# A change to a kernel

A Trainium2 kernel in Tile. Each change is traced through the code before it is run; then its result is given, and at the end why.

## The inputs

The reference program's inputs, by name, type and shape:

~~~text
x: float32 [4, 128, 96, 96]
L0_conv_in_proj_w: float32 [512, 32]
L0_conv_in_proj_b: float32 [512]
L0_conv_dw_w: float32 [256, 1, 5]
L0_conv_ssm_in_w: float32 [32, 256]
L0_conv_ssm_delta_w: float32 [32, 256]
L0_conv_ssm_delta_b: float32 [32]
L0_conv_ssm_b_w: float32 [32, 256]
L0_conv_ssm_b_b: float32 [32]
L0_conv_ssm_c_w: float32 [32, 256]
L0_conv_ssm_c_b: float32 [32]
L0_conv_ssm_d: float32 [32]
L0_conv_ssm_out_w: float32 [256, 32]
L0_conv_mix_w: float32 [256, 64]
L0_conv_mix_b: float32 [256]
L0_conv_out_proj_w: float32 [128, 256]
L0_conv_out_proj_b: float32 [128]
L0_conv_fuse_w: float32 [128, 512]
L0_conv_fuse_b: float32 [128]
~~~

## The kernel

This version passes the check below.

~~~python
from contextlib import ExitStack
import concourse.bass as bass
import concourse.tile as tile
from concourse import mybir
from concourse._compat import with_exitstack
from concourse.masks import make_identity
F32 = mybir.dt.float32
I32 = mybir.dt.int32
AF = mybir.ActivationFunctionType
ALU = mybir.AluOpType
P = 128
B, DIM, HH, WW = 4, 128, 96, 96
L = HH * WW
HID, MH, K = 256, 32, 5
GN_GROUPS, GN_EPS = 32, 1e-5
DMIN, DMAX = 0.999, 0.9999
MID, HALF = 0.99945, 0.00044998
PAD = K // 2
R = 4
LN = 16
NS = HH // LN
N = LN * WW // R
M = WW // R
LAG = 6
UB = 8
NP = NS * R
TURN = (1, 2, 3, 0)
@with_exitstack
def conv_preact_kernel(
    ctx: ExitStack,
    tc: tile.TileContext,
    xr: bass.AP,
    xs: bass.AP,
    small: bass.AP,
    fuse: bass.AP,
    main: bass.AP,
    out: bass.AP,
):
    nc = tc.nc
    wp = ctx.enter_context(tc.tile_pool(name="weights", bufs=1))
    big = ctx.enter_context(tc.tile_pool(name="big", bufs=1))
    sp = ctx.enter_context(tc.tile_pool(name="stats", bufs=2))
    ps = ctx.enter_context(tc.tile_pool(name="psum", bufs=1, space=bass.MemoryType.PSUM))
    dp = ctx.enter_context(tc.tile_pool(name="kept", bufs=1, space=bass.MemoryType.DRAM))
    acc = big.tile([P, R, HH, M], F32, name="acc")
    accf = acc.rearrange("p r h m -> p (r h m)")
    x_in = [big.tile([P, R, N + 1], F32, name=f"x_in{s}") for s in range(2)]
    phases = [
        (b, order, dirs)
        for b in range(B)
        for order, dirs in (("V", ((0, 2), (1, 3))), ("H", ((2, 0), (3, 1))))
    ]
    units = []
    for ph, (b, order, dirs) in enumerate(phases):
        for st in range(NS):
            for k, p in enumerate(TURN):
                for s in range(2):
                    units.append(
                        {
                            "b": b,
                            "order": order,
                            "lay": dirs[s][0],
                            "dir": dirs[s][1],
                            "st": st,
                            "step": ph * NS + st,
                            "p": p,
                            "s": s,
                            "end": k == R - 1,
                            "id": f"{ph}_{st}_{p}_{s}",
                        }
                    )
    NU = len(units)
    psum = ps.tile([P, 8, 512], F32, name="psum")
    SSM, TAPS, PROJ = 0, 0, (4, 5)
    FRONT = (7, 6, 2, 3)
    def bank(i):
        return psum[:, i, :]
    def mm(o, col, lhsT, rhs, start, stop):
        r = slice(32 * col, 32 * col + 32)
        nc.tensor.matmul(o[r, : rhs.shape[-1]], lhsT, rhs, start=start, stop=stop,
                         skip_group_check=True)
    gmeans = wp.tile([P, 2, P], F32, name="gmean")
    gmean = gmeans[:, 0, :]
    per = DIM // GN_GROUPS
    nc.gpsimd.memset(gmean, 1.0 / per)
    for base, step, mult in ((0, -per, 1), (per - 1, per, -1)):
        nc.gpsimd.affine_select(
            out=gmean,
            in_=gmean,
            compare_op=ALU.is_ge,
            fill=0.0,
            base=base,
            pattern=[[step, GN_GROUPS], [0, per]],
            channel_multiplier=mult,
        )
    for e in range(2):
        nc.gpsimd.tensor_copy(gmeans[:, 1, bass.ts(e, 64)], gmeans[:, 0, bass.ts(1 - e, 64)])
    gmask = wp.tile([P, 4], F32, name="gmask")
    nc.gpsimd.memset(gmask, 1.0)
    for base, step, mult in ((0, -MH, 1), (MH - 1, MH, -1)):
        nc.gpsimd.affine_select(
            out=gmask,
            in_=gmask,
            compare_op=ALU.is_ge,
            fill=0.0,
            base=base,
            pattern=[[step, 4]],
            channel_multiplier=mult,
        )
    SC = 384
    NSC = L // SC
    stats, free = {}, [FRONT[1]]
    def stats_of(b):
        if b not in stats:
            stats[b] = sp.tile([P, NSC, 6], F32, tag="bn", name=f"bn_{b}")
        return stats[b]
    def product(o, lhsT, rhs):
        for c in range(4):
            mm(o, c, lhsT[:, 32 * c : 32 * c + 32], rhs, True, True)
    def stats_first(b):
        mv = sp.tile([P, 2], F32, tag="mv", name=f"mv_{b}")
        nc.vector.bn_aggr(mv, stats[b].rearrange("p c s -> p (c s)"))
        yield
        pm = bank(free[0])
        product(pm[:, 0:1], gmean, mv[:, 0:1])
        mean = sp.tile([P, 1], F32, tag="mean", name=f"mean_{b}")
        nc.vector.tensor_copy(mean, pm[:, 0:1])
        dev = sp.tile([P, 1], F32, tag="dev", name=f"dev_{b}")
        nc.vector.tensor_sub(dev, mv[:, 0:1], mean)
        ex = sp.tile([P, 1], F32, tag="ex", name=f"ex_{b}")
        nc.vector.scalar_tensor_tensor(ex, dev, dev, mv[:, 1:2], ALU.mult, ALU.add)
        gm4 = sp.tile([P, 4], F32, tag="gm4", name=f"gm4_{b}")
        nc.vector.tensor_scalar_mul(gm4, gmask, mean)
        yield
        pv = bank(free[0])
        for e in range(2):
            product(pv[:, e : e + 1], gmeans[:, e, :], ex)
        var = sp.tile([P, 2], F32, tag="var", name=f"var_{b}")
        nc.vector.tensor_scalar_add(var, pv[:, 0:2], GN_EPS)
        inv = sp.tile([P, 2], F32, tag="inv", name=f"inv_{b}")
        std = sp.tile([P, 2], F32, tag="err", name="std")
        nc.scalar.activation(std, var, AF.Sqrt)
        nc.scalar.activation(first_table, std[:, 0:1], AF.Silu)
        nc.vector.reciprocal(inv, std)
        yield
        wns = sp.tile([P, 2, P], F32, tag="wn", name=f"wn_{b}")
        for e in range(2):
            nc.vector.tensor_scalar_mul(wns[:, e, :], w_in[:, e, :], inv[:, e : e + 1])
        wn = wns[:, 0, :]
        bn = sp.tile([P, 8], F32, tag="bnorm", name=f"bnorm_{b}")
        stats[b] = (wns, bn)
        yield
        pb = bank(free[0])
        product(pb[:, 0:4], wn, gm4)
        for g in range(4):
            for q in range(R):
                mm(pb[:, 4 + g : 5 + g], q, wn[0:32, 32 * g : 32 * g + 32], mean[0:32, :], True, True)
        nc.vector.tensor_sub(bn, b_in, pb[:, 0:8])
        nc.vector.tensor_scalar_mul(bn[:, 2:4], bn[:, 2:4], 0.5)
    def stats_finish(b):
        mv, mean, dev, ex, gm4, var, inv, err, wns, bn = (
            sp.tile([P] + shape, F32, tag=tag, name=f"{tag}_{b}")
            for tag, shape in (
                ("mv", [2]), ("mean", [1]), ("dev", [1]), ("ex", [1]), ("gm4", [4]), ("var", [2]),
                ("inv", [2]), ("err", [2]), ("wn", [2, P]), ("bnorm", [8]),
            )
        )
        wn, pm = wns[:, 0, :], bank(7)
        def newton():
            nc.gpsimd.tensor_mul(err, inv, inv)
            nc.gpsimd.tensor_mul(err, err, var)
            nc.gpsimd.tensor_scalar(err, err, -0.5, 1.5, ALU.mult, ALU.add)
            nc.gpsimd.tensor_mul(inv, inv, err)
        def gather():
            nc.vector.bn_aggr(mv, stats[b].rearrange("p c s -> p (c s)"))
        def means():
            product(pm[:, 0:1], gmean, mv[:, 0:1])
        def spreads():
            nc.vector.tensor_copy(mean, pm[:, 0:1])
            nc.gpsimd.tensor_sub(dev, mv[:, 0:1], mean)
            nc.gpsimd.tensor_mul(ex, dev, dev)
            nc.gpsimd.tensor_add(ex, ex, mv[:, 1:2])
            nc.gpsimd.tensor_scalar(gm4, gmask, mean, None, ALU.mult)
        def variances():
            for e in range(2):
                product(pm[:, e : e + 1], gmeans[:, e, :], ex)
        def guess():
            bits = inv.bitcast(I32)
            nc.vector.tensor_single_scalar(bits, var.bitcast(I32), 1, ALU.logical_shift_right)
            nc.vector.tensor_scalar(bits, bits, -1.0, float(0x5F3759DF), ALU.mult, ALU.add)
            newton()
        def scale_w():
            for e in range(2):
                nc.gpsimd.tensor_scalar(wns[:, e, :], w_in[:, e, :], inv[:, e : e + 1], None, ALU.mult)
        def biases():
            product(pm[:, 0:4], wn, gm4)
            for g in range(4):
                for q in range(R):
                    mm(pm[:, 4 + g : 5 + g], q, wn[0:32, 32 * g : 32 * g + 32], mean[0:32, :], True, True)
        def finish():
            nc.vector.tensor_sub(bn, b_in, pm[:, 0:8])
            nc.gpsimd.tensor_scalar(bn[:, 2:4], bn[:, 2:4], 0.5, None, ALU.mult)
            stats[b] = (wns, bn)
        return {
            (0, 0): gather,
            (1, 1): means,
            (1, 2): spreads,
            (2, 1): variances,
            (2, 2): lambda: nc.vector.tensor_scalar_add(var, pm[:, 0:2], GN_EPS),
            (3, 0): guess,
            (4, 0): newton,
            (5, 0): newton,
            (6, 0): scale_w,
            (7, 1): biases,
            (7, 2): finish,
        }
    def half(s):
        return slice(64 * s, 64 * s + 64)
    def fresh(step):
        return step * UB < NU and step % NS < NS // 2
    def load_front(step, s, r, q):
        if fresh(step):
            un = units[step * UB + s]
            nc.sync.dma_start(
                x_in[s][r, q, :], xs[un["b"], un["lay"], r, q, bass.ds(un["st"] * N, N + 1)]
            )
    def gate_at(un):
        return (un["p"] + PAD) % R, (un["p"] + PAD) // R
    def mirror(n):
        if n % NP < NP // 2:
            return None
        st, k = divmod(n % NP, R)
        return (NS - 1 - st) * R + TURN.index(R - 1 - TURN[k])
    def load_gate(i):
        if i < NU and mirror(i // 2) is None:
            un = units[i]
            q, _ = gate_at(un)
            nc.sync.dma_start(
                x_in[un["s"]][half(1 - un["s"]), q, :],
                xs[un["b"], un["lay"], half(1 - un["s"]), q, bass.ds(un["st"] * N, N + 1)],
            )
    def load(src, name, queue=nc.sync):
        t = wp.tile(list(src.shape), F32, tag=name, name=name)
        queue.dma_start(t, src)
        return t
    def load_x(chunks):
        for c, n in chunks:
            nc.sync.dma_start(accf[:, bass.ds(c * SC, n * SC)], xr[b0, :, bass.ds(c * SC, n * SC)])
            for e in range(c, c + n):
                nc.vector.bn_stats(stats_of(b0)[:, e, :], accf[:, bass.ts(e, SC)])
    rp = ctx.enter_context(tc.tile_pool(name="shared", bufs=1))
    def shared():
        return rp.tile([P, 16 * P], F32, tag="shared", name="shared")
    b0 = phases[0][0]
    mid = wp.tile([P, 1], F32, name="mid")
    nc.gpsimd.memset(mid, MID)
    first_table = wp.tile([P, 1], F32, name="first_table")
    nc.gpsimd.memset(first_table, 1.0)
    nc.scalar.activation(first_table, first_table, AF.Sqrt)
    w_small = load(small, "small", nc.scalar)
    load_x([(0, 1), (1, 1), (2, 1), (3, 2), (5, 2), (7, 3), (10, 4), (14, 4), (18, 4), (22, 2)])
    w_out_fuse = shared()
    nc.sync.dma_start(w_out_fuse[:, 0 : 2 * HID + 4 * P], fuse)
    w_main = load(main, "main")
    for s in range(2):
        load_front(0, s, half(s), slice(0, R))
    for i in range(UB):
        load_gate(i)
    w_dw = w_small[:, 0:64].rearrange("p (s g m) -> p s g m", s=2, g=4)
    b_in, w_tap, b_proj = w_small[:, 64:72], w_small[:, 72:77], w_small[:, 77:79]
    d_sb, b_mix, b_out, b_fuse = (w_small[:, a:b] for a, b in ((79, 80), (80, 82), (82, 83), (83, 84)))
    w_edge = w_small[:, 84:86]
    w_out = w_out_fuse[:, 0:HID]
    w_fuse = w_out_fuse[:, HID : HID + 4 * P].rearrange("p (d c) -> p d c", d=4)
    w_mix = w_out_fuse[:, HID + 4 * P : 2 * HID + 4 * P].rearrange("p (j c) -> p j c", j=2)
    w_of = w_out_fuse[:, 2 * HID + 4 * P :].rearrange("p (d j c) -> p d j c", d=4, j=2)
    w_in, w_proj = (
        w_main[:, bass.ts(e, HID)].rearrange("p (j c) -> p j c", j=2) for e in range(2)
    )
    w_so = w_main[:, bass.ts(2, HID)]
    def less_of(p):
        return 1 if p < 2 else 0
    def less_rows(s, p):
        low = 64 * ((less_of(p) + s + 1) % 2)
        return slice(low, low + 64)
    band = wp.tile([P, 2, R, 4, 32], F32, name="band")
    less = wp.tile([P, R, 4, 32], F32, name="less")
    w_fin = wp.tile([P, 4, 2, P], F32, name="w_fin")
    b_fin = wp.tile([P, 1], F32, name="b_fin")
    id32 = wp.tile([P, 32], F32, name="id32")
    ident = w_out_fuse[:, 2 * HID + 4 * P : 2 * HID + 5 * P]
    make_identity(nc, ident)
    for q in range(R):
        r = slice(32 * q, 32 * q + 32)
        nc.gpsimd.tensor_copy(id32[r, :], ident[r, r])
    for s in range(2):
        for p in range(R):
            for k in range(2):
                r, to = slice(0, P), band[:, s, p]
                if k == less_of(p):
                    r, to = less_rows(s, p), less[:, p]
                m = R * k - p + R - 1
                shape = [r.stop - r.start, 4, 32]
                nc.gpsimd.tensor_mul(
                    to[r],
                    id32[r].unsqueeze(1).broadcast_to(shape),
                    w_dw[r, s, :, m : m + 1].broadcast_to(shape),
                )
    nc.gpsimd.tensor_scalar_mul(b_proj[64:P, 0:1], b_proj[64:P, 0:1], 0.5)
    nc.gpsimd.tensor_scalar_mul(
        w_proj[:, :, 2 * MH : 3 * MH], w_proj[:, :, 2 * MH : 3 * MH], 0.5
    )
    wk = ctx.enter_context(tc.tile_pool(name="work", bufs=2))
    gates = [wk.tile([P, 2, 2, N], F32, tag=f"gate{e}", bufs=1, name=f"gate{e}") for e in range(2)]
    kept = [
        [dp.tile([P, 2, 2, N], F32, tag=f"kept{e}_{m}", name=f"kept{e}_{m}") for m in range(NP // 2)]
        for e in range(2)
    ]
    chunks = {}
    chunk_plan = {}
    for ph in range(0, 2 * B - 2, 2):
        singles = [ph * NP + t for t in range(NP) if t % R > 1]
        places = singles * 2
        if ph == 0:
            places = singles[2:] * 2 + [LAG - 1, NP - 4, NP - 3, NP - 2]
        for c, t in enumerate(sorted(places)):
            chunk_plan.setdefault(t, []).append((ph // 2 + 1, c))
    def chunks_of(t):
        return chunk_plan.get(t, [])
    def load_chunks(t):
        ahead = chunks_of(t - 1) + chunks_of(t) + chunks_of(t + 1)
        for b, c in ahead:
            if (b, c) not in loaded and len(chunks) < 3:
                loaded.add((b, c))
                chunks[b, c] = wk.tile([P, SC], F32, tag="xs", bufs=3, name=f"xs_{b}_{c}")
                nc.sync.dma_start(chunks[b, c], xr[b, :, bass.ts(c, SC)])
    loaded = set()
    def stats_chunks(t):
        for b, c in chunks_of(t):
            if (b, c) not in chunks:
                load_chunks(t)
            nc.vector.bn_stats(stats_of(b)[:, c, :], chunks.pop((b, c)))
    sils = {}
    kept_sil = [
        [dp.tile([P, 2, 2, N + 1], F32, tag=f"sil{e}_{g}", name=f"sil{e}_{g}") for g in range(R)]
        for e in range(2)
    ]
    def front(i, banks):
        for _ in front_parts(i, banks):
            pass
    def front_parts(i, banks, half=False):
        step, g = divmod(i, R)
        if step * UB >= NU:
            return
        st = step % NS
        if st in (NS // 2, NS // 2 + 1):
            sils[step] = sils[step - 1 - 2 * (st - NS // 2)]
        elif st == NS - 1 and g < 3:
            load_silu(step, (g + 1,))
        elif g == 0 and fresh(step):
            sils[step] = wk.tile([P, 2, 2, 4, N + 1], F32, tag="sil", name=f"sil_{step}")
        if fresh(step):
            yield from compute_front(step, g, banks, half)
        if st == 0:
            for j in range(2):
                edges(step, g, j, nc.gpsimd)
        after_front(step, g)
    def edges(step, g, j, engine):
        sil = sils[step]
        if j == 0:
            for s in range(2):
                engine.memset(sil[64 * s : 64 * s + 64, s, 0, g, 0:1], 0.0)
        elif g < 2:
            engine.memset(sil[:, :, 1, g, 0:1], 0.0)
    def after_front(step, g):
        if step % NS == NS - 2:
            for s in range(2):
                load_front(step + 2, s, half(s), slice(g, g + 1))
        elif step % NS < NS - 2:
            if g == R - 1:
                for s in range(2):
                    load_front(step + 1, s, slice(64 * s, 64 * s + 32), slice(0, R))
            for s in range(2):
                load_front(step + 1, s, slice(64 * s + 32, 64 * s + 64), slice(g, g + 1))
        if g == R - 1 and fresh(step):
            keep_lone(step)
        if step and step % NS == 0:
            keep_silu(step, g)
    def keep_silu(step, g):
        nc.sync.dma_start(kept_sil[step // NS % 2][g], sils[step][:, :, :, g, :])
    def load_silu(step, gs):
        if 0 in gs:
            sils[step] = wk.tile([P, 2, 2, 4, N + 1], F32, tag="sil", name=f"sil_{step}")
        for g in gs:
            nc.sync.dma_start(sils[step][:, :, :, g, :], kept_sil[step // NS % 2][g])
    def in_proj(step, g, s, j, bk):
        for c in range(4):
            in_proj_tile(step, g, s, j, bk, c)
    def in_proj_tile(step, g, s, j, bk, c):
        wn = stats[units[step * UB]["b"]][0]
        r = slice(64 * s + 32 * j, 64 * s + 32 * j + 32)
        m, q = (c, g) if j else (g, R - 1 - c if s else c)
        mm(bank(bk), c, wn[r, s, 32 * m : 32 * m + 32], x_in[s][r, q, :], True, True)
    def silu(step, g, s, j, bk):
        bn = stats[units[step * UB]["b"]][1]
        nc.scalar.activation(
            sils[step][:, s, j, g, :],
            bank(bk)[:, : N + 1],
            AF.Silu,
            bias=bn[:, 1:2] if j else bn[:, 4 + g : 5 + g],
        )
    def silu_both(step, g, j, b0):
        bn = stats[units[step * UB]["b"]][1]
        nc.scalar.activation(
            sils[step][:, :, j, g, :],
            psum[:, b0 : b0 + 2, : N + 1],
            AF.Silu,
            bias=bn[:, 1:2] if j else bn[:, 4 + g : 5 + g],
        )
    def compute_front(step, g, banks, half=False):
        parts = [(s, j) for s in range(2) for j in range(2)]
        for s, j in parts:
            in_proj(step, g, s, j, banks[2 * s + j])
        yield
        for s, j in parts:
            silu(step, g, s, j, banks[2 * s + j])
            if half and (s, j) == (0, 1):
                yield
    def gate(bi, s, j, to):
        un = units[bi]
        q, off = gate_at(un)
        r = slice(64 * (1 - s) + 32 * j, 64 * (1 - s) + 32 * j + 32)
        nc.tensor.matmul(bank(to)[:, :N], stats[un["b"]][0][r, s, :], x_in[s][r, q, off : off + N],
                         start=True, stop=True)
    def gate_tile(n, s, j, to, c):
        un = units[2 * n + s]
        q, off = gate_at(un)
        r = slice(64 * (1 - s) + 32 * j, 64 * (1 - s) + 32 * j + 32)
        mm(bank(to), c, stats[un["b"]][0][r, s, bass.ts(c, 32)], x_in[s][r, q, off : off + N],
           True, True)
    turning = (6, 0, 2)
    def ssm(bi, s):
        k = bi - NU + 8 + s
        return turning[k % 3] if bi >= NU - 8 else SSM + 2 * s
    def out_of(bi, s, j):
        z = tbs[bi]
        r = slice(64 * j + 32 * s, 64 * j + 32 * s + 32)
        nc.tensor.matmul(bank(ssm(bi, s) + j)[:, :N], w_so[r, bass.ts(j, P)], z[r, :],
                         start=(bi, s) not in seeded, stop=True, skip_group_check=True)
    def out_tile(bi, s, j, c):
        r = slice(64 * j + 32 * s, 64 * j + 32 * s + 32)
        mm(bank(ssm(bi, s) + j), c, w_so[r, bass.ds(j * P + 32 * c, 32)], tbs[bi][r, :], False, True)
    seeded = set()
    def under(bi, s):
        seeded.add((bi, s))
        nc.scalar.copy(psum[:, ssm(bi, s) : ssm(bi, s) + 2, :N], us[bi][:, s])
    def tanh_one(n, to, s, j, bk):
        bn = stats[units[2 * n]["b"]][1]
        nc.scalar.activation(
            to[:, s, j, :], bank(bk)[:, :N], AF.Tanh, bias=bn[:, 2 + j : 3 + j], scale=0.5
        )
    def tanh_into(n, to, j, source):
        bn = stats[units[2 * n]["b"]][1]
        nc.scalar.activation(to, source, AF.Tanh, bias=bn[:, 2 + j : 3 + j], scale=0.5)
    def keep(n):
        return kept[n // NP % 2][n % NP]
    old_gates = {}
    def tile_of(n):
        return gates[n % 2]
    def load_kept(n):
        m = mirror(n)
        if n % NP < 3 and 1 < n < NU // 2:
            nc.sync.dma_start(tile_of(n), kept[n // NP % 2][n % NP])
        if n < NU // 2 - R and m is not None:
            nc.sync.dma_start(tile_of(n), kept[n // NP % 2][m])
    def load_last(t):
        n = NU // 2 - R
        if t == n:
            lasts.append(wk.tile([P, 2, 2, 4, N + 1], F32, tag="sil", name="last_gates"))
        for e in ((0, 1), (), (2,), (3,))[t - n]:
            old_gates[n + e] = lasts[0][:, :, :, e, :N]
            nc.sync.dma_start(old_gates[n + e], kept[n // NP % 2][mirror(n + e)])
    lasts = []
    def gating(bi, s):
        v = units[bi + s]["v"] = us[bi][:, s]
        m = mirror(bi // 2)
        if m is None:
            g = tile_of(bi // 2)[:, s]
        else:
            g = old_gates.get(bi // 2, tile_of(bi // 2))[:, 1 - s, :, ::-1]
        pz = psum[:, ssm(bi, s) : ssm(bi, s) + 2, :N]
        if (bi, s) not in seeded:
            nc.vector.tensor_add(pz, pz, v)
        nc.vector.scalar_tensor_tensor(v, g, 1.0, pz, ALU.add, ALU.mult)
    us = {}
    def columns(step, sil, k):
        if fresh(step):
            return sil[..., k : k + N]
        return sil[..., 1 - k : 1 - k + N][..., ::-1]
    def blocks(step):
        return [sils[step][:, s if fresh(step) else 1 - s, 0] for s in range(2)]
    def conv(i, banks, alone=False):
        step, p = units[i]["step"], units[i]["p"]
        sil, k, b0 = blocks(step), less_of(p), min(banks)
        for s in range(2):
            for g in range(4):
                mm(bank(b0 + s), g, band[:, s, p, g, :], columns(step, sil[s][:, g, :], 1 - k),
                   True, alone)
    def alone(p):
        return p in (0, R - 1)
    edge_sil = [
        [dp.tile([4, 4, 32, N + 1], F32, tag=f"edge{e}_{st}", name=f"edge{e}_{st}") for st in range(NS // 2)]
        for e in range(2)
    ]
    lone = {}
    def edge_of(step):
        st = step % NS
        return edge_sil[step // NS % 2][st if fresh(step) else NS - 1 - st]
    def keep_lone(step):
        for e, r in enumerate((slice(96, P), slice(0, 32))):
            for s in range(2):
                nc.sync.dma_start(
                    edge_of(step)[2 * e + s].rearrange("g c n -> c g n"), sils[step][r, s, 0, :, :]
                )
    def load_lone(step):
        lone[step] = wk.tile([P, 4, N + 1], F32, tag="lone", bufs=1, name=f"lone_{step}")
        nc.sync.dma_start(lone[step], edge_of(step).rearrange("a g c n -> (g c) a n"))
    def add_lone(i, banks):
        step, p = units[i]["step"], units[i]["p"]
        k = less_of(p)
        if fresh(step):
            slots = lone[step][:, 0::3] if p else lone[step][:, 2:0:-1]
        else:
            slots = lone[step][:, 1:3] if p else lone[step][:, 3::-3]
        nc.vector.scalar_tensor_tensor(
            us[i][:, :, 0, :],
            columns(step, slots, k),
            w_edge[:, 1 - k : 2 - k],
            psum[:, banks[0] : banks[0] + 2, :N],
            ALU.mult,
            ALU.add,
        )
    def conv_less(i, banks, copy=True):
        step, p = units[i]["step"], units[i]["p"]
        sil, k, b0 = blocks(step), less_of(p), min(banks)
        for g in range(4):
            for s in range(2):
                r = less_rows(s, p)
                mm(bank(b0 + s), g, less[r, p, g, :], columns(step, sil[s][r, g, :], k),
                   False, True)
        if copy:
            copy_u(i, banks)
    def copy_u(i, banks):
        b0 = min(banks)
        if banks == PROJ:
            for s in range(2):
                nc.scalar.copy(us[i][:, s, 0, :], bank(b0 + s)[:, :N])
        else:
            nc.scalar.copy(us[i][:, :, 0, :], psum[:, b0 : b0 + 2, :N])
    def less_both(i, banks):
        step, p = units[i]["step"], units[i]["p"]
        sil, k = blocks(step), less_of(p)
        for g in range(4):
            for s in range(2):
                r = less_rows(s, p)
                mm(bank(banks[s]), g, less[r, p, g, :], columns(step, sil[s][r, g, :], k), False, True)
    def new_u(i):
        us[i] = wk.tile([P, 2, 2, N], F32, tag="u", bufs=LAG + 2, name=f"u_{units[i]['id']}")
    def taps(i, ks, first=None):
        un = units[i]
        step = un["step"]
        sil = sils[step][:, :, 1] if fresh(step) else sils[step][:, ::-1, 1, ::-1]
        part = psum[:, TAPS : TAPS + 2, :N]
        for k in ks:
            off, q = divmod(un["p"] + k, R)
            src = columns(step, sil[:, :, q, :], off)
            if k == 0 and first:
                first.tensor_scalar_mul(part, src, w_tap[:, 0:1])
            elif k == 0:
                nc.scalar.activation(part, src, AF.Copy, scale=w_tap[:, 0:1])
            else:
                nc.vector.scalar_tensor_tensor(
                    us[i][:, :, 1, :] if k == K - 1 else part,
                    src,
                    w_tap[:, k : k + 1],
                    part,
                    ALU.mult,
                    ALU.add,
                )
    scans, tbs, tms = {}, {}, {}
    qb, qc, qa, qs = (slice(MH * i, MH * (i + 1)) for i in range(4))
    def proj(i, banks, apart=False, between=None):
        step, p = units[i]["step"], units[i]["p"]
        if step not in scans:
            t0 = wk.tile([P, N, R], F32, tag="t0", name=f"t0_{step}")
            scans[step] = t0.rearrange("p n r -> p r n")
        ta = scans[step]
        tb = tbs[i] = wk.tile([P, N], F32, tag="t1", bufs=LAG + 1, name=f"t1_{units[i]['id']}")
        turns = [(e, j) for j in ((1, 0) if i else (0, 1)) for e in range(2)]
        apart = apart or not i
        for e, j in sorted(turns) if apart and i else turns:
            if i == 0 and (e, j) == (0, 0):
                first = front_parts(R, (5, 4, 2, 3), half=True)
                next(first)
                next(first)
                first_tap(2)
                for _ in first:
                    pass
            for c, cols in enumerate(((qb, qb, qa, qa), (qs, qs, qc, qc))[e]):
                first, end = (j == 0, j == 1) if apart else (j == 1, j == 0)
                mm(bank(banks[e]), c, w_proj[:, j, cols], us[i][:, c % 2, j, :], first, end)
        pa, pb = (bank(bk)[:, :N] for bk in banks)
        tm = tms[i] = wk.tile([P, N], F32, tag="tm", bufs=1, name=f"tm_{units[i]['id']}")
        nc.scalar.activation(tm, pa, AF.Tanh, bias=b_proj[:, 0:1])
        if between:
            between()
        nc.scalar.copy(tb[0:64, :], pb[0:64, :])
        by_scalar = i == NU - 2 or i > 2 * NP and i // 2 % NP == 7
        if by_scalar:
            nc.scalar.activation(
                ta[64:P, p, :], tm[64:P, :], AF.Identity, bias=mid[64:P, :], scale=HALF
            )
        nc.scalar.activation(tb[64:P, :], pb[64:P, :], AF.Tanh, bias=b_proj[64:P, 1:2])
        if not by_scalar:
            nc.gpsimd.tensor_scalar(*decay(i))
        nc.gpsimd.tensor_mul(ta[0:64, p, :], tb[0:64, :], tm[0:64, :])
    def decay(i):
        a = scans[units[i]["step"]][64:P, units[i]["p"], :]
        return (a, tms[i][64:P, :], HALF, MID, ALU.mult, ALU.add)
    def scale_s(i):
        s = tbs[i][0:64, :]
        nc.scalar.activation(s, s, AF.Copy, scale=d_sb[0:64, 0:1])
    def first_tap(i):
        if i < NU:
            taps(i, range(1))
    def scan(step, part):
        ta = scans[step]
        seq = ta.rearrange("p r n -> p (n r)")
        r = bass.ts(part, R * N // 2)
        if part:
            init = ta[64:P, R - 1, N // 2 - 1 : N // 2]
        elif units[step * UB]["st"] == 0:
            init = 0.0
        else:
            init = scans[step - 1][64:P, R - 1, N - 1 : N]
        nc.vector.tensor_tensor_scan(
            seq[64:P, r], seq[64:P, r], seq[0:64, r], init, ALU.mult, ALU.add
        )
    def outputs(i, copy=nc.gpsimd.tensor_copy, engine=nc.gpsimd, r=slice(0, N)):
        ta, tb, p = scans[units[i]["step"]], tbs[i], units[i]["p"]
        engine.tensor_mul(ta[0:64, p, r], tb[64:P, r], ta[64:P, p, r])
        engine.tensor_add(tb[0:64, r], ta[0:64, p, r], tb[0:64, r])
        if copy:
            copy(tb[64:P, :], tb[0:64, :])
    done, reload = [], []
    def planes(t, at):
        r, lines = at
        return t.rearrange("p (r h m) -> p r h m", r=R, m=M)[:, r, lines, :]
    def send():
        for b, at in done:
            nc.sync.dma_start(planes(out[b], at), planes(accf, at))
            if b + 1 < B:
                reload.append((b + 1, at))
        done.clear()
    def with_bias(bu):
        return bu["order"] == "H" and bu["st"] >= NS // 2
    def accumulate(bu, bk, adder=nc.gpsimd, last=False):
        b, s, p, st = bu["b"], bu["s"], bu["p"], bu["st"]
        py = bank(bk)
        direct, biased = last and (s == 1 or bu["order"] == "H"), with_bias(bu)
        for j in range(2):
            for c in range(4):
                mm(py, c, w_fin[:, bu["dir"], j, 32 * c : 32 * c + 32], bu["v"][:, j, :],
                   j == 0, j == 1)
        y = py[:, :N]
        if not direct:
            ys = wk.tile([P, N], F32, tag="ys", bufs=4, name=f"ys_{bu['id']}")
            if biased:
                nc.scalar.activation(ys, y, AF.Identity, bias=b_fin)
            else:
                nc.scalar.copy(ys, y)
            y = ys
        if s == 1:
            y, p, st = y[:, ::-1], R - 1 - p, NS - 1 - st
        if bu["order"] == "V":
            part = acc.rearrange("p r (m q) c -> p m q r c", q=R)[
                :, :, p, :, bass.ds(st * LN // R, LN // R)
            ]
            y = y.rearrange("p (c r m) -> p m r c", r=R, m=M)
        else:
            part = acc[:, p, bass.ts(st, LN), :]
            y = y.rearrange("p (h m) -> p h m", m=M)
        def add():
            if direct and biased:
                adder.scalar_tensor_tensor(part, y, b_fin, part, ALU.add, ALU.add)
            else:
                adder.tensor_add(part, y, part)
            k = TURN.index(bu["p"])
            if bu["order"] == "H" and bu["st"] >= NS // 2:
                lines = bass.ts(st, LN)
                if b + 1 == B and bu["st"] == NS - 1 and k > 1:
                    done.append((b, (slice(p, p + 1), lines)))
                elif k == 1:
                    done.append((b, (slice(1, 3), lines)))
                elif k == 3:
                    done.append((b, (slice(0, R, 3), lines)))
        return add
    later = {}
    def piece(t, place):
        later.pop((t % NP, place), lambda: None)()
    waiting, held = [], []
    def recurrence(t):
        i, k = 2 * t, t % R
        if k < 2 and 0 <= t // R - 1 < NU // UB:
            scan(t // R - 1, k)
        if 0 <= i - 10 < NU:
            outputs(i - 10)
    def head_banks(t):
        return PROJ if t % 2 or t >= LAG else FRONT[1::-1]
    early = [None]
    def pair(t):
        i = 2 * t
        banks = head_banks(t)
        if t == R:
            load_lone(1)
        if t:
            new_u(i)
            taps(i, range(1, K))
            single = alone(units[i]["p"])
            conv(i, banks, single)
            if single:
                add_lone(i, banks)
            else:
                conv_less(i, banks, False)
                for s in range(2):
                    nc.vector.tensor_copy(us[i][:, s, 0, :], bank(min(banks) + s)[:, :N])
            first_tap(i + 2)
            front(t + R, FRONT if banks == PROJ else (5, 4, 2, 3))
        recurrence(t)
        stats_chunks(t)
        load_chunks(t + 2)
        proj(i, banks)
        n, s = divmod(t, 2)
        if s == 0:
            early[0] = tile_of(n) if n < 2 else shared()[:, : 4 * N].rearrange(
                "p (s j n) -> p s j n", s=2, j=2
            )
        for j in range(2):
            gate(2 * n, s, j, 2 + j)
        for j in range(2):
            tanh_one(n, early[0], s, j, 2 + j)
        load_gate(2 * n + s + UB)
        for g in {0: (0, 1), 1: (2, 3)}.get(t, ()):
            keep_silu(0, g)
        if s:
            nc.sync.dma_start(kept[0][n], early[0])
        if t > 0:
            s = tbs[i - 2][0:64, :]
            nc.gpsimd.tensor_scalar(s, s, d_sb[0:64, 0:1], None, ALU.mult)
    def pair_on(t):
        i, k, n, end = 2 * t, t % R, t - LAG, NU // 2
        bi, last = 2 * n, t == end - 1
        late = n > 1 and (n - 1) % (NP * 2) == 0
        un = units[i]
        single = alone(un["p"])
        step, g = divmod(t + R, R)
        fronted, gated = fresh(step), None
        if mirror(n + 1) is None and (n + 1) % NP > 2:
            gated = n + 1
            to = tile_of(gated)
        elif t % NP in (17, 18, 19) and t + LAG + 1 < end:
            gated = t + LAG + 1
            shift = t % NP - 17
            if shift == 0:
                early[0] = shared()[:, : 5 * N].rearrange("p (e n) -> p e n", n=N)
            to = early[0]
        banks, w = (PROJ, FRONT[:2]) if fronted else ((6, 7), PROJ)
        adder = (nc.vector, True) if last else ()
        front(t + R, FRONT)
        if k == 0 and un["st"] == NS // 2:
            lone[un["step"]] = lone[un["step"] - 1]
        elif k == 0:
            load_lone(un["step"])
        if not fronted:
            under(bi, 1)
        if k in (1, 3) or late:
            for b, at in reload:
                nc.sync.dma_start(planes(accf, at), planes(xr[b], at))
            reload.clear()
        if t < end - 2:
            send()
        new_u(i)
        taps(i, range(1, K))
        conv(i, banks, single)
        if single:
            add_lone(i, banks)
        recurrence(t)
        piece(t, 0)
        stats_chunks(t)
        if t + 2 < end:
            load_chunks(t + 2)
        if fronted:
            under(bi, 1)
            under(bi, 0)
        for add in held:
            add()
        held.clear()
        def add_next(bk):
            if n:
                add = accumulate(waiting.pop(0), bk, *adder)
                held.append(add) if late or k == R - 1 and not last else add()
        add_next(w[0])
        if not fronted:
            if not single:
                conv_less(i, banks, False)
            under(bi, 0)
            if not single:
                copy_u(i, banks)
        add_next(w[1])
        if fronted:
            if not single:
                conv_less(i, banks)
            if t % NP == 20:
                scale_s(i - 4)
            scale_s(i - 2)
        def gate_of(s, j, bk):
            if gated is not None:
                gate(2 * gated, s, j, bk)
        gate_of(1, 1, 4)
        out_of(bi, 0, 0)
        out_of(bi, 0, 1)
        out_of(bi, 1, 1)
        gate_of(1, 0, 7)
        gate_of(0, 0, 6)
        out_of(bi, 1, 0)
        gate_of(0, 1, 5)
        piece(t, 1)
        for s in range(2):
            gating(bi, s)
            if s == 0 and gated is not None:
                for x, y in ((1, 4), (0, 5)):
                    if gated % NP > 2:
                        tanh_one(gated, to, x, 1, y)
                    else:
                        spot = to[:, (1 - x - shift) % 5]
                        tanh_into(gated, spot, 1, bank(y)[:, :N])
                        nc.sync.dma_start(keep(gated)[:, x, 1], spot)
        piece(t, 2)
        first_tap(i + 2)
        if gated is not None:
            if gated % NP > 2:
                both = to[:, :, 0]
            else:
                spot = 2 - shift
                both = to[:, spot : spot + 2]
            tanh_into(gated, both, 0, psum[:, 6:8, :N])
        if un["order"] == "V" and un["b"] + 1 < B and un["st"] == NS - 1 and k == R - 1:
            later.update(stats_finish(un["b"] + 1))
        if gated is not None:
            for s in range(2):
                load_gate(2 * gated + s + UB)
        if t % NP in (14, 15, 16, 17):
            for s in range(2):
                load_gate(2 * (t + 10) + s)
        if gated is not None:
            if gated % NP > 2:
                nc.sync.dma_start(keep(gated), to)
            else:
                nc.sync.dma_start(keep(gated)[:, :, 0], both)
        load_kept(n + 2)
        if last:
            for s in range(2):
                under(bi + 2, s)
            outputs(i - 8, None)
        proj(i, PROJ, not fronted)
        if not late:
            for add in held:
                add()
            held.clear()
        if not fronted and (t % NP != 19 or t + R >= end):
            scale_s(i - 2)
        waiting.extend(units[bi : bi + 2])
        if t >= end - 4:
            load_last(t)
        if not fronted and step % NS == NS - 2 and g == R - 1:
            load_silu(step + 1, (0,))
        if n % (NP * 2) == 0:
            send()
    def tail():
        first, end = NU // 2 - LAG, NU // 2
        wait = []
        def ssm_out(n):
            for s in range(2):
                for j in range(2):
                    out_of(2 * n, s, j)
        def z_copy(n):
            nc.scalar.copy(tbs[2 * n][64:P, :], tbs[2 * n][0:64, :])
        def gate_units(n):
            for s in range(2):
                gating(2 * n, s)
                under(2 * n + 2, s)
        def product(n, s, bk):
            if s == 0:
                accumulate(units[2 * n], bk)()
            else:
                wait.append(accumulate(units[2 * n + 1], bk, nc.vector, True))
        def add():
            wait.pop(0)()
            send()
        z_copy(first + 1)
        ssm_out(first)
        gate_units(first)
        adds = [accumulate(waiting.pop(0), bk) for bk in (4, 5)]
        scale_s(NU - 2)
        for part in range(2):
            scan(NU // UB - 1, part)
            outputs(2 * first + 4, None, r=bass.ts(part, N // 2))
        ssm_out(first + 1)
        outputs(2 * first + 8, None)
        for held_add in adds:
            held_add()
        gate_units(first + 1)
        outputs(2 * first + 6, None, nc.vector)
        outputs(2 * first + 10, None)
        product(first, 0, 4)
        product(first, 1, 5)
        z_copy(first + 2)
        product(first + 1, 0, 4)
        add()
        ssm_out(first + 2)
        for n in range(first + 2, end - 1):
            gate_units(n)
            z_copy(n + 1)
            product(n - 1, 1, 5)
            add()
            product(n, 0, 4)
            ssm_out(n + 1)
        send()
        last = 2 * (end - 1)
        half = N // 2
        for s in range(2):
            bu = units[last + s]
            v = us[last][:, s]
            g = old_gates[last // 2][:, 1 - s, :, ::-1]
            for e in range(2):
                r = bass.ts(e, half)
                pz = psum[:, ssm(last, s) : ssm(last, s) + 2, r]
                nc.vector.scalar_tensor_tensor(v[:, :, r], g[:, :, r], 1.0, pz, ALU.add, ALU.mult)
        spots = iter((5, 4, 2, 3, 7, 6))
        for i, s, e in ((-2, 1, 0), (-1, 0, 0), (-1, 0, 1), (-2, 1, 1), (-1, 1, 0), (-1, 1, 1)):
            i += NU // 2
            bu = units[2 * i + s]
            r = bass.ts(e, half)
            py = bank(next(spots))
            for j in range(2):
                for c in range(4):
                    mm(py, c, w_fin[:, bu["dir"], j, 32 * c : 32 * c + 32], us[2 * i][:, s, j, r],
                       j == 0, j == 1)
            y = py[:, :half]
            lines = bu["st"] * LN + e * LN // 2
            if s:
                lines = HH - lines - LN // 2
                y = y[:, ::-1]
            r = R - 1 - bu["p"] if s else bu["p"]
            part = acc[:, r, bass.ds(lines, LN // 2), :]
            y = y.rearrange("p (h m) -> p h m", m=M)
            if not with_bias(bu):
                nc.vector.tensor_add(part, y, part)
            else:
                nc.vector.scalar_tensor_tensor(part, y, b_fin, part, ALU.add, ALU.add)
            if s and bu["end"]:
                at = slice(r, r + 1), bass.ds(lines, LN // 2)
            elif e:
                at = slice(r, r + 1), bass.ts(NS - 1 - bu["st"] if s else bu["st"], LN)
            else:
                continue
            nc.sync.dma_start(planes(out[bu["b"]], at), planes(accf, at))
    def start():
        def filler(n):
            nc.tensor.matmul(
                bank(7)[:, :n], accf[:, bass.ds(10 * SC, P)], accf[:, bass.ds(10 * SC, n)],
                start=True, stop=True,
            )
        def outer(d, i, copy):
            for j in range(2):
                nc.tensor.matmul(
                    bank(i)[:, bass.ts(j, P)], w_out[:, bass.ts(j, P)], w_fuse[:, d, :],
                    start=True, stop=True,
                )
            copy(w_of[:, d].rearrange("p j c -> p (j c)"), bank(i)[:, : 2 * P])
        def inner(ds, i):
            for n, (d, j) in enumerate((d, j) for d in ds for j in range(2)):
                nc.tensor.matmul(
                    bank(i)[:, bass.ts(n, P)], w_mix[:, j, :], w_of[:, d, j, :],
                    start=n == 0, stop=True, skip_group_check=True,
                )
            to = w_fin[:, ds[0] : ds[-1] + 1].rearrange("p d j c -> p (d j c)")
            nc.vector.tensor_scalar_mul(to, bank(i), 0.5)
        pieces = stats_first(b0)
        for n in (512, 512, 512):
            filler(n)
        next(pieces)
        for n in (512, 512):
            filler(n)
        next(pieces)
        outer(0, 0, nc.scalar.copy)
        outer(1, 1, nc.scalar.copy)
        next(pieces)
        outer(2, 4, nc.scalar.copy)
        next(pieces)
        outer(3, 5, nc.vector.tensor_copy)
        filler(128)
        for _ in pieces:
            pass
        sils[0] = wk.tile([P, 2, 2, 4, N + 1], F32, tag="sil", name="sil_0")
        banks = ((2, 3), (6, 7), (0, 1), (4, 5)), ((2, 3), (6, 7), (4, 5), (2, 3))
        def burst(j, g):
            for s in range(2):
                in_proj(0, g, s, j, banks[j][TURN.index(g) if j else g][s])
        def silus(j, g):
            for s in range(2):
                silu(0, g, s, j, banks[j][TURN.index(g) if j else g][s])
            edges(0, g, j, nc.vector)
        def load_rows(j, r):
            for s in range(2):
                load_front(1, s, slice(64 * s + 32 * j, 64 * s + 32 * j + 32), r)
        for g in range(R):
            burst(0, g)
        silus(0, 0)
        burst(1, TURN[0])
        silus(0, 1)
        burst(1, TURN[1])
        silus(0, 2)
        inner((0, 1), 0)
        inner((2, 3), 1)
        for w in (w_of, w_fuse):
            for e in (2, 1):
                nc.gpsimd.tensor_add(w[:, 0:e], w[:, 0:e], w[:, e : 2 * e])
        load_rows(0, slice(0, R))
        load_rows(1, slice(TURN[0], TURN[0] + 1))
        silus(0, 3)
        new_u(0)
        burst(1, TURN[2])
        silus(1, TURN[0])
        taps(0, (0,), nc.vector)
        burst(1, TURN[3])
        load_rows(1, slice(TURN[1], R))
        load_rows(1, slice(0, TURN[0]))
        silus(1, TURN[1])
        taps(0, (1,))
        conv(0, head_banks(0))
        silus(1, TURN[2])
        taps(0, (2,))
        silus(1, TURN[3])
        conv_less(0, head_banks(0))
        taps(0, (3, 4))
        keep_lone(0)
        load_lone(0)
        pf = bank(3)
        terms = [(w_of[:, 0, j, :], b_mix[:, j : j + 1]) for j in range(2)] + [(w_fuse[:, 0, :], b_out)]
        for i, (lhsT, rhs) in enumerate(terms):
            nc.tensor.matmul(pf[:, 0:1], lhsT, rhs, start=(i == 0), stop=(i == len(terms) - 1))
        nc.scalar.activation(b_fin, pf[:, 0:1], AF.Identity, bias=b_fuse)
    with tc.manual_schedule(
        engines={
            nc.tensor.engine, nc.vector.engine, nc.scalar.engine, nc.gpsimd.engine, nc.sync.engine
        }
    ):
        start()
        for t in range(LAG):
            pair(t)
        for t in range(LAG, NU // 2):
            pair_on(t)
        tail()
_NAMES = ["xr", "xs", "small", "fuse", "main"]
def kernel(**inputs):
    import numpy as np
    import concourse.bacc as bacc
    from concourse.bass_utils import run_bass_kernel_spmd
    v = {k.removeprefix("L0_conv_"): np.asarray(a) for k, a in inputs.items()}
    x = v["x"]
    def halves(wT):
        return wT.reshape(2, P, -1).transpose(1, 0, 2)
    seq_h = x.reshape(B, DIM, L)
    seq_v = x.transpose(0, 1, 3, 2).reshape(B, DIM, L)
    seqs = np.stack([seq_v, seq_v[:, :, ::-1], seq_h, seq_h[:, :, ::-1]], axis=1)
    seqs[:, 1::2] = np.roll(seqs[:, 1::2], 64, axis=2)
    seqs = np.pad(seqs, ((0, 0), (0, 0), (0, 0), (PAD, PAD)))
    dw = np.pad(v["dw_w"].reshape(HID, K)[:P].reshape(4, 32, K), ((0, 0), (0, 0), (R - 1, R)))
    bb, cb, db = v["ssm_b_b"], v["ssm_c_b"], v["ssm_delta_b"]
    mix = np.zeros((P, 2, P), np.float32)
    for g in range(4):
        r = slice((g % 2) * 64, (g % 2) * 64 + 64)
        mix[r, g // 2, r] = v["mix_w"][g * 64 : (g + 1) * 64, :]
    w_in = v["in_proj_w"].reshape(4, P, 32).transpose(0, 2, 1).reshape(P, P)
    small = [
        np.stack([dw[..., q : q + 8] for q in range(R)])
        .transpose(0, 2, 1, 3)[[[0, 3], [1, 2], [2, 1], [3, 0]]]
        .transpose(0, 2, 1, 3, 4),
        v["in_proj_b"].reshape(4, P).T,
        np.tile(v["in_proj_b"][:P].reshape(4, 32).T, (R, 1)),
        v["dw_w"].reshape(HID, K)[P:],
        np.concatenate([bb, bb, db, db]),
        np.concatenate([cb, cb, cb, cb]),
        np.tile(v["ssm_d"], 4),
        v["mix_b"].reshape(2, P).T,
        v["out_proj_b"],
        v["fuse_b"],
        v["dw_w"].reshape(HID, K)[:P, [K - 1, 0]],
    ]
    fuse = [v["out_proj_w"], v["fuse_w"].reshape(DIM, 4, DIM).transpose(2, 1, 0), mix]
    main = [
        w_in,
        np.roll(w_in, 64, axis=0),
        halves(
            np.concatenate(
                [v["ssm_b_w"], v["ssm_c_w"], v["ssm_delta_w"], v["ssm_in_w"]], axis=0
            ).T
        ),
        np.tile(v["ssm_out_w"].T, (4, 1)),
    ]
    laid = {
        "xr": x.reshape(B, DIM, HH, M, R).transpose(0, 1, 4, 2, 3).reshape(B, DIM, L),
        "xs": seqs.reshape(B, 4, DIM, L // R + 1, R).transpose(0, 1, 2, 4, 3),
    }
    for name, parts in (("small", small), ("fuse", fuse), ("main", main)):
        laid[name] = np.concatenate([a.reshape(P, -1) for a in parts], axis=1)
    nc = bacc.Bacc(
        "TRN2", target_bir_lowering=False, num_devices=1, dynamic_dma_scratch_size=512
    )
    arrays, args = {}, []
    for name in _NAMES:
        a = np.ascontiguousarray(laid[name])
        arrays[f"in_{name}"] = a
        args.append(
            nc.dram_tensor(
                f"in_{name}", a.shape, mybir.dt.from_np(a.dtype), kind="ExternalInput"
            ).ap()
        )
    res = nc.dram_tensor("out_0", (B, DIM, L), F32, kind="ExternalOutput").ap()
    with tile.TileContext(nc) as tc:
        conv_preact_kernel(tc, *args, res)
    r = run_bass_kernel_spmd(nc, [arrays], core_ids=[0])
    y = r.results[0]["out_0"].reshape(B, DIM, R, HH, M)
    return np.ascontiguousarray(y.transpose(0, 1, 3, 4, 2)).reshape(B, DIM, HH, WW)
~~~

## The check

Each version is built for the chip and then run in the instruction-level simulator with its race detector on. The run must end, and the outputs must be finite and agree with the reference within bounds. A version can fail by a data race, a semaphore race, a deadlock, NaN or inf, wrong values, a read of memory that it has not written, or a refusal by the build. The simulator fills memory that was never written with NaN and refuses most reads of bytes that still belong to an earlier tile. Tile gives a tile its slot at its first write; tiles of one tag take their slots in the order in which the code first writes them, while other ready work may be reordered; a deadlock over slots is found when the kernel is built. The race detector takes semaphore waits and drains, with what follows from them, as order. Queue order serves between TensorE's matmuls and transposes, except in the row-tile case below; on another engine it does not order a compute instruction's write after an earlier compute instruction's read, whatever the distance. It also counts as data races, when nothing orders them, two engines on one PSUM bank and 32-partition quadrant, reads included; two matmuls from different row tiles of one tiling mode into one bank and quadrant; and two Pool instructions in which different Q7 cores both read or both write the same 16 partitions, the cores being counted from each operand's start partition. A wait on an engine's compute instruction covers its earlier compute instructions. Most reads of SBUF or PSUM bytes last written under another tensor's name are refused, padding included.

## Change 1, to the kernel above

~~~diff
--- before.py
+++ after.py
@@ -341,6 +341,9 @@
                 load_chunks(t)
             nc.vector.bn_stats(stats_of(b)[:, c, :], chunks.pop((b, c)))
     sils = {}
+    def new_sil(of):
+        t = wk.tile([P, 4, 2, 2, N + 1], F32, tag="sil", name=f"sil_{of}")
+        return t.rearrange("p g s j n -> p s j g n")
     kept_sil = [
         [dp.tile([P, 2, 2, N + 1], F32, tag=f"sil{e}_{g}", name=f"sil{e}_{g}") for g in range(R)]
         for e in range(2)
@@ -358,7 +361,7 @@
         elif st == NS - 1 and g < 3:
             load_silu(step, (g + 1,))
         elif g == 0 and fresh(step):
-            sils[step] = wk.tile([P, 2, 2, 4, N + 1], F32, tag="sil", name=f"sil_{step}")
+            sils[step] = new_sil(step)
         if fresh(step):
             yield from compute_front(step, g, banks, half)
         if st == 0:
@@ -390,7 +393,7 @@
         nc.sync.dma_start(kept_sil[step // NS % 2][g], sils[step][:, :, :, g, :])
     def load_silu(step, gs):
         if 0 in gs:
-            sils[step] = wk.tile([P, 2, 2, 4, N + 1], F32, tag="sil", name=f"sil_{step}")
+            sils[step] = new_sil(step)
         for g in gs:
             nc.sync.dma_start(sils[step][:, :, :, g, :], kept_sil[step // NS % 2][g])
     def in_proj(step, g, s, j, bk):
@@ -476,7 +479,7 @@
     def load_last(t):
         n = NU // 2 - R
         if t == n:
-            lasts.append(wk.tile([P, 2, 2, 4, N + 1], F32, tag="sil", name="last_gates"))
+            lasts.append(new_sil("last"))
         for e in ((0, 1), (), (2,), (3,))[t - n]:
             old_gates[n + e] = lasts[0][:, :, :, e, :N]
             nc.sync.dma_start(old_gates[n + e], kept[n // NP % 2][mirror(n + e)])
@@ -750,10 +753,12 @@
         for j in range(2):
             tanh_one(n, early[0], s, j, 2 + j)
         load_gate(2 * n + s + UB)
-        for g in {0: (0, 1), 1: (2, 3)}.get(t, ()):
+        if n == 2 and s:
+            nc.sync.dma_start(keep(n), early[0])
+        for g in {0: (0,), 1: (1,), 4: (2, 3)}.get(t, ()):
             keep_silu(0, g)
-        if s:
-            nc.sync.dma_start(kept[0][n], early[0])
+        if t > 3:
+            nc.sync.dma_start(keep(t - 4), tile_of(t - 4))
         if t > 0:
             s = tbs[i - 2][0:64, :]
             nc.gpsimd.tensor_scalar(s, s, d_sb[0:64, 0:1], None, ALU.mult)
@@ -1012,7 +1017,7 @@
         filler(128)
         for _ in pieces:
             pass
-        sils[0] = wk.tile([P, 2, 2, 4, N + 1], F32, tag="sil", name="sil_0")
+        sils[0] = new_sil(0)
         banks = ((2, 3), (6, 7), (0, 1), (4, 5)), ((2, 3), (6, 7), (4, 5), (2, 3))
         def burst(j, g):
             for s in range(2):
~~~

### Trace

1. The hunks in order.
   - Hunk 1 adds `new_sil(of)`. It allocates a `[P, 4, 2, 2, N + 1]` tile of tag "sil" in `wk` (bufs=2) and returns the view `p s j g n`.
   - Hunk 2: `front_parts` allocates `sils[step]` through it.
   - Hunk 3: `load_silu` does the same.
   - Hunk 4: `load_last` does the same, under the name `sil_last`.
   - Hunk 5, in `pair(t)`: `keep_silu(0, g)` moves from t=0 (g 0, 1) and t=1 (g 2, 3) to t=0 (g 0), t=1 (g 1) and t=4 (g 2, 3). The gate stores to `kept[0][n]` move from t=1, 3, 5 to t=4 (`keep(0)`), t=5 (`keep(1)`) and t=5 (`keep(2)` from `early[0]`).
   - Hunk 6: `start` allocates `sils[0]` through `new_sil`.

2. Layout, hunks 1 to 4 and 6. Element count per partition is 4·2·2·385 before and after, so the slot is equally large. The view has shape (P, 2, 2, 4, 385), the index order that every user expects.
   - `silu` writes `sils[step][:, s, j, g, :]`, a unit-step run of 385.
   - `edges` uses `sil[:, :, 1, g, 0:1]`, still rows by strides.
   - `blocks` takes `[:, s, 0]`, giving (P, 4, 385) with a larger g step; `columns` slices only the last dim.
   - `taps` takes `sils[step][:, ::-1, 1, ::-1]` and then one q, so s and n remain, which is two free dims.
   - `keep_silu` reads `[:, :, :, g, :]`, which is now one contiguous run of 4·385 elements, the same element order as `kept_sil`'s `[P, 2, 2, N + 1]`.
   - `load_last` reads `lasts[0][:, :, :, e, :N]`, shape (P, 2, 2, 384), matching `kept`.
   
   Partition stays in dim 0 throughout, as the Trainium skill's SBUF page demands. No fault here.

3. Gate stores, hunk 5. `keep(n)` is `kept[n // NP % 2][n % NP]` with NP=24, so `keep(0..2)` is `kept[0][0..2]`, as before.
   - At t=4, `tile_of(0)` is `gates[0]`, written by `tanh_one` at t=0 and t=1 since `early[0] = tile_of(n) if n < 2`. At t=5, `tile_of(1)` is `gates[1]`, written at t=2 and t=3.
   - Does anything overwrite either tile first? For n=2 `early[0]` is `shared()`, so t=4 and t=5 touch neither gate tile. The next overwrites are `load_kept(2)` at t=6 into `gates[0]`, and `tanh_one` for gated=3 at t=8 into `gates[1]`. Both come later in the code, and Tile orders them.
   - `keep(2)` is stored at t=5 before `load_kept(2)` reads it at t=6.
   
   Contents and order hold.

4. `keep_silu` moved to t=4: which tile does it read, and is that tile still in its slot? It reads `sils[0][:, :, :, g, :]` for g=2, 3. The tag "sil" has two slots. First writes in code order: `sils[0]` in `start`; `sils[1]` at t=0, where `proj(0)` runs `front_parts(R, ...)`, i=4, step 1, g=0; then `front(5..7)` at t=1..3 fill the rest of step 1. At t=4, `front(t + R, ...)` is `front(8)`: `divmod(8, 4)` gives step 2, g=0. `fresh(2)` holds (2·8 is below NU, 2 % 6 < 3), st=2 is neither 3 nor 4, so `sils[step] = new_sil(step)` makes the third tile. It must take the slot of `sils[0]`.

5. When is that slot free? Release of a tile depends on all its accessors. In the old code the last uses of `sils[0]` come no later than t=3: conv and taps for units of step 0, with the stores at t=0 and t=1. In the new code the accessors include `keep_silu(0, 2)` and `keep_silu(0, 3)` at t=4. Inside `pair(4)` the order is `front(t + R, ...)`, then `recurrence`, `stats_chunks`, `load_chunks`, `proj`, the two `gate` matmuls, `tanh_one`, `load_gate`, and only then `keep_silu`. So the first write to `sils[2]`, the ACTIVATE of `silu(2, 0, 0, 0, 5)`, precedes two remaining reads of `sils[0]` and must wait for them.

6. Can those two stores overtake? Their own data is ready: g=2 and g=3 of `sils[0]` were written in `start`. They are sync DMAs, and the sync engine is listed in `manual_schedule(engines={... nc.sync.engine})`, which names all five engines, so the written order per engine is what is taken to hold. What lies ahead of them on sync in `pair(4)`?
   - `after_front(2, 0)` calls `load_front(3, ...)`, and `fresh(3)` is false, so nothing.
   - `load_gate(2 * n + s + UB)` with n=2, s=0 is `load_gate(12)`. `mirror(6)` is None, so it issues.

7. What does `load_gate(12)` wait for? Unit 12 is pair 6, k=2, p=3, so q=(3+2)%4=1. It writes `x_in[0][64:128, 1, :]`. Unit 4 is pair 2, also k=2, p=3, q=1; `gate(4, 0, j, 2 + j)` at t=4 reads `x_in[0]` rows 64..95 and 96..127, q=1. So the DMA waits for both gate matmuls of t=4.

8. What do the gate matmuls wait for? They write banks 2 and 3. `head_banks(4)` is `FRONT[1::-1]` = (6, 7), not PROJ, so `front(8)` uses banks (5, 4, 2, 3). `in_proj` of (s=1, j=0) fills bank 2 and of (1, 1) bank 3; `silu` on ScalarE reads them into `sils[2]`. The gate matmuls must follow those reads.

9. The cycle closes: silu into `sils[2]` waits for the slot of `sils[0]`; the slot waits for `keep_silu(0, 2)` and `keep_silu(0, 3)`; those sit behind `load_gate(12)` on sync; `load_gate(12)` waits for the gate matmuls of t=4; these wait for silu to empty banks 2 and 3. The scalar queue adds a second block: `manual_schedule` names the scalar engine too, so `proj`'s Tanh and `tanh_one` also stand behind the stuck silu.

10. Could a different slot be used? `sils[1]` holds the other one and is read by `conv` and `taps` from t=4 on, and again through `sils[4] = sils[1]`. No third slot exists. Were sync free to be reordered, the two stores could pass `load_gate(12)` and the cycle would open; with the sync engine in the manual schedule this is not expected.

11. Other places. `kept_sil[0][2..3]` is first read by `load_silu(5, ...)`, far later. `load_last` has the same size and tag, and its position is unchanged. No race or unwritten read is found.

12. Forecast: the layout change and gate stores hold. The late `keep_silu` at t=4 reads `sils[0]` after `sils[2]` has asked for its slot, with a sync DMA in between that depends on that very write. A slot deadlock is expected, found while the kernel is built, before any simulated value exists.

Verdict before the run: it deadlocks (chance of passing: 5 in 100).

### Result

The version deadlocked.

~~~text
DeadlockException: Deadlock detected!
Tile sil_2_737 (needed by I-754, InstActivation from kernel.py::409) is waiting for a slot of tag 'sil' of pool 'work' (bufs=2); all of that tag's slots are held by sil_0_291, sil_1_439.
If the tiles on a line above must be live at the same time, raise bufs= for their tag or give some of them another tag.
  line 1146, in kernel: with tile.TileContext(nc) as tc:
~~~

## Trying a fix

Steps 4, 5 and 9 found this: `sil_2_737` is the tile of step 2, its writer I-754 the silu ACTIVATE, and `sil_0_291` is held by the stores of g 2 and 3 at t=4. The last safe turn for them is t=3.

~~~diff
--- before.py
+++ after.py
@@ -756,5 +756,5 @@
         if n == 2 and s:
             nc.sync.dma_start(keep(n), early[0])
-        for g in {0: (0,), 1: (1,), 4: (2, 3)}.get(t, ()):
+        for g in {0: (0,), 1: (1,), 3: (2, 3)}.get(t, ()):
             keep_silu(0, g)
         if t > 3:
~~~

At t=3 both stores stand before `front(8)` asks for the slot, and the sync work ahead of them needs only step 1 or earlier, so the first write of `sil_2` waits only on work already issued. The source rows were written in `start`. What remains is a fault that the build error hid, in the new layout or in the moved gate stores; their order and shapes hold on recount. Chance of passing: 88 in 100.

The patched version passed the check.

The run confirms that t=3 frees the slot in time; the patch cures the fault and keeps the layout and the moved gate stores, no part of which was tested alone. It was not run on a chip. It gives up the delay of two stores to t=4. "The last safe turn for them is t=3" is too strict: stores placed at t=4 before `front(t + R, ...)` would also precede the slot's next first write.

## Why change 1 failed

The deciding rule, from the message and the check, is that a tile of a full tag gets its slot at its first write, and only once a holder of a slot is released, which needs all its reads. In the kernel above, `{0: (0, 1), 1: (2, 3)}` kept all four stores in t=0 and t=1, ahead of the third tile's first write. The message names the holders, not the cycle; the route through `load_gate(12)` is likely.

On a chip. The build stops while the instructions are being ordered, so no program exists and nothing reaches a chip.

The trace in hindsight. The forecast was right. Step 5 decided it, and steps 6 to 9 close a cycle that agrees with the message. Step 10's "is read by `conv` and `taps` from t=4 on" is false: `first_tap(i + 2)` at t=3 is `first_tap(8)`, a tap of step 1, so `sils[1]` is read from t=3; the conclusion stands. Step 2's "`load_last` reads" is false as well: that view is the destination of its DMA from `kept`, so `load_last` writes it; the shapes match all the same. Step 6's list of what lies ahead on sync omits `load_lone(1)`, issued at `if t == R`.

Steps 6 and 10 rest on an assumption that `manual_schedule` holds the sync queue to written order. The results show that stores at t=4, in the place change 1 gave them, did not free the slot and that stores at t=3 did; they do not name what blocked the former. The layout and gate stores that steps 2 and 3 cleared are unchanged in the patched version, which passed.

To carry over. When a store that reads a rotating tile is moved later, find the first write of the tile that will take its slot: the store must not come after that write in a fixed per-engine order, behind another instruction on its queue that depends on that write.
